# A change to a kernel

A Trainium2 kernel in Tile for eight cores. Each change is traced through the code before it is run; then its result is given, and at the end why.

## The inputs

From the reference program:

~~~python
kernel_name = 'mk_vit_tower_d1_tok_img2048_r4_2ebb69'
~~~

The reference program's inputs, by name, type and shape, before any split over the cores:

~~~text
x: bfloat16 [4, 1, 128, 128]
L0_tok_blocks: bfloat16 [512, 64]
L0_attn_w_qkv: bfloat16 [1536, 512]
L0_attn_w_proj: bfloat16 [512, 512]
L0_attn_b_proj: bfloat16 [512]
L0_ffn_up_weight: bfloat16 [2048, 512]
L0_ffn_down_weight: bfloat16 [512, 2048]
L0_ffn_up_scale: bfloat16 [2048]
L0_ffn_down_scale: bfloat16 [512]
L0_ffn_output_scale: bfloat16 [1]
~~~

## The kernel

This version passes the check below.

~~~python
import concourse.bass as bass
import concourse.tile as tile
from concourse import mybir
from concourse.libnrt import PhysicalAddress, get_dma_mask_from_physical, logical_to_physical_core_id
BF = mybir.dt.bfloat16
F32 = mybir.dt.float32
ALU = mybir.AluOpType
AF = mybir.ActivationFunctionType
AX = mybir.AxisListType
ET = mybir.EngineType
NODE = 128
def input_shard_spec():
    return {
        "x": (("core_a", "hbm"), None, None, None),
        "L0_attn_w_proj": (None, ("core_b", "hbm")),
        "L0_ffn_up_weight": (("core_b", "hbm"), None),
        "L0_ffn_down_weight": (None, ("core_b", "hbm")),
        "L0_ffn_up_scale": ("core_b",),
    }
def phys_of(arm, r):
    lg = arm.logical - arm.logical % 8 + r
    return logical_to_physical_core_id(lg, arm.node_id_4, trn_type="TRN2")
def mask_to(arm, r):
    return get_dma_mask_from_physical(arm.pa.phys, phys_of(arm, r))
def dst(arm, r, ap, sem):
    pa = PhysicalAddress.from_phys(phys_of(arm, r))
    assert pa.rid == arm.pa.rid
    return bass.Dst(ap, rid=pa.rid, pnc=pa.pnc, write_sem=sem.sem)
def send(cc, arm, r, out_ap, in_ap, sem, loc):
    pa = PhysicalAddress.from_phys(phys_of(arm, r))
    assert pa.rid == arm.pa.rid
    cc.remote_dma(out_ap, in_ap, remote_sem=sem, pid=pa.pnc, routing_id=pa.rid, dma_engine_mask=mask_to(arm, r), local_sem=loc)
def n_engines(arm, src, d):
    return bin(get_dma_mask_from_physical(phys_of(arm, src), phys_of(arm, d))).count("1")
def kernel(tc, ins, outs):
    nc = tc.nc
    with tc.sbuf_pool(name="sb", bufs=1) as sb, tc.psum_pool(name="ps", bufs=1) as ps:
        atr = sb.tile([128, 2, 2, 128], BF, name="atr")
        yrecv = sb.tile([128, 512], BF, name="yrecv")
        fin = sb.tile([128, 2, 8, 256], BF, name="fin")
        wpr = sb.tile([128, 4, 513], BF, name="wpr")
        upr = sb.tile([128, 4, 512], BF, name="upr")
        mtq = sb.tile([128, 2, 128], BF, name="mtq")
        dnr = sb.tile([128, 4, 512], BF, name="dnr")
        with tc.manual_schedule():
            with tc.collective(replica_groups=[list(range(8))],
                               shared_outs=[atr[:], yrecv[:], fin[:], wpr[:], upr[:], dnr[:], mtq[:]], sems=11) as cc:
                body(tc, nc, ins, outs, sb, ps, cc, atr, yrecv, fin, wpr, upr, dnr, mtq)
def body(tc, nc, ins, outs, sb, ps, cc, atr, yrecv, fin, wpr, upr, dnr, mtq):
    out = outs[0]
    x = ins["x"]
    blocks = ins["L0_tok_blocks"]
    w_qkv = ins["L0_attn_w_qkv"]
    w_proj = ins["L0_attn_w_proj"]
    b_proj = ins["L0_attn_b_proj"]
    up_w = ins["L0_ffn_up_weight"]
    down_w = ins["L0_ffn_down_weight"]
    up_s = ins["L0_ffn_up_scale"]
    down_s = ins["L0_ffn_down_scale"]
    out_s = ins["L0_ffn_output_scale"]
    mm, tp = nc.tensor.matmul, nc.tensor.transpose
    V, S, G = nc.vector, nc.scalar, nc.gpsimd
    s_at, s_y, s_f, s_wp, s_up, s_dn, s_loc = cc.sems[0:2], (cc.sems[2], cc.sems[9]), cc.sems[3:5], cc.sems[5], cc.sems[6], cc.sems[7], cc.sems[8]
    s_q = cc.sems[10]
    def arms():
        return tc.SwitchCoreId([ET.Pool], n=NODE)
    def trp(dt=BF):
        return ps.tile([128, 1024 if dt is BF else 512], dt, tag="tr", bufs=2, name="tr")
    sm = ps.tile([128, 512], F32, tag="sm", bufs=1, name="sm")
    def mmp():
        return ps.tile([128, 512], F32, tag="mm", bufs=5, name="mm")
    xj = sb.tile([16, 128, 8], BF, name="xj")
    b_nat = sb.tile([128, 4, 64], BF, name="b_nat")
    nc.sync.dma_start(out=b_nat[:], in_=blocks[:, :].rearrange("(c p) k -> p c k", p=128))
    S.dma_start(out=xj[:], in_=x[0, 0, :, :].rearrange("r (j b) -> j r b", b=8))
    pid = nc.sync.partition_id()
    own = nc.sync.snap((pid // 2) % 2)
    w_nat = sb.tile([128, 2, 2, 512], BF, name="w_nat")
    wq_nat = sb.tile([128, 512], BF, name="wq_nat")
    for s, o in ((1, 2), (0, 1)):
        nc.sync.dma_start(
            out=w_nat[:, s, :, :],
            in_=w_qkv[bass.ds(own * 256 + 512 * o, 256), :].rearrange("(b p) n -> p b n", p=128),
        )
    nc.sync.dma_start(out=wq_nat[:], in_=w_qkv[bass.ds(nc.sync.snap(pid % 4) * 128, 128), :])
    sc_rows = sb.tile([128, 128], BF, name="sc_rows")
    V.memset(sc_rows[:], 0.0)
    hb = nc.sync.snap(pid % 2)
    for o, k in ((4, hb), (12, nc.sync.snap(1 - hb))):
        nc.sync.dma_start(out=sc_rows[o:o + 4, :], in_=up_s[bass.ds(k * 512, 512)].rearrange("(r c) -> r c", c=128))
    wp_nat = sb.tile([128, 4, 128], BF, name="wp_nat")
    nc.sync.dma_start(out=wp_nat[:], in_=w_proj[:, :].rearrange("(b p) e -> p b e", p=128))
    up_nat = sb.tile([128, 4, 512], BF, name="up_nat")
    dn_nat = sb.tile([128, 4, 512], BF, name="dn_nat")
    for k in range(2):
        nc.sync.dma_start(out=up_nat[:, 2 * k:2 * k + 2, :], in_=up_w[k * 256:(k + 1) * 256, :].rearrange("(b p) d -> p b d", p=128))
    for k in range(1):
        nc.sync.dma_start(out=dn_nat[:, 2 * k:2 * k + 2, :], in_=down_w[k * 256:(k + 1) * 256, :].rearrange("(b p) h -> p b h", p=128))
    ds_r = sb.tile([128, 512], BF, name="ds_r")
    ds_b = sb.tile([128, 512], BF, name="ds_b")
    eps5 = sb.tile([128, 1], F32, name="eps5")
    V.memset(eps5[:], 1e-5)
    ones = sb.tile([128, 256], BF, name="ones")
    V.memset(ones[:], 1.0)
    warm = sb.tile([128, 1], F32, name="warm")
    S.activation(warm[:], eps5[:], AF.Sqrt)
    wps = mmp()
    def heat(n, w=256):
        for i in range(n):
            mm(wps[0:64, 0:w], lhsT=ones[:, 0:64], rhs=ones[:, 0:w], start=True, stop=True)
    heat(8)
    identx = sb.tile([128, 129], BF, name="identx")
    def heat2(n, w=256):
        for i in range(n):
            mm(wps[64:66, 0:w], lhsT=ones[:, 0:2], rhs=ones[:, 0:w], start=True, stop=True)
    ident = identx[:, 0:128]
    V.memset(identx[:, 128:129], 1.0 / 512.0)
    G.memset(ident, 1.0)
    G.affine_select(out=ident, in_=ident, pattern=[[-1, 128]], compare_op=ALU.is_equal, fill=0.0, base=0, channel_multiplier=1)
    ones_m = sb.tile([128, 2], BF, name="ones_m")
    V.memset(ones_m[:], 1.0 / 512.0)
    uT = sb.tile([128, 256], BF, name="uT")
    V.memset(uT[64:128, :], 0.0)
    V.memset(uT[64:67, :], 1.0)
    bcT = sb.tile([128, 512], BF, name="bcT")
    V.memset(bcT[64:128, :], 0.0)
    c64 = sb.tile([128, 1], BF, name="c64")
    V.memset(c64[:], 1.0 / 64.0)
    usq_h = sb.tile([128, 128], BF, name="usq_h")
    nmh = sb.tile([128, 2], BF, name="nmh")
    V.memset(nmh[64:128, :], 0.0)
    cs_x = sb.tile([128, 1], F32, name="cs")
    V.memset(cs_x[0:64, :], -1.0 / 32.0)
    V.memset(cs_x[64:128, :], 1.0)
    cs = cs_x[0:66, :]
    ones_mm = sb.tile([128, 128], BF, name="ones_mm")
    V.memset(ones_mm[:], 1.0 / 512.0)
    bcN = sb.tile([128, 4, 128], BF, name="bcN")
    V.memset(bcN[:, :, 66:128], 0.0)
    sgn = sb.tile([66, 2], F32, name="sgn")
    V.memset(sgn[64:66, 0:1], -1.0)
    V.memset(sgn[64:65, 0:1], 1.0)
    V.memset(sgn[64:66, 1:2], -1.0)
    V.memset(sgn[64:65, 1:2], 0.0)
    sqn = sb.tile([128, 4, 2], BF, name="sqn")
    mean_f = sb.tile([128, 1], F32, name="mean_f")
    V.memset(mean_f[:], 1.0 / 512.0)
    s1 = sb.tile([128, 2], F32, name="s1")
    v_ext = sb.tile([128, 2, 2, 132], BF, name="v_ext")
    pid_a = S.partition_id()
    own_a = S.snap((pid_a // 2) % 2)
    oth_a = S.snap(1 - own_a)
    rs_b = sb.tile([128, 128], BF, name="rs_b")
    V.memset(rs_b[:], 0.0)
    mrow = sb.tile([128, 1], BF, name="mrow")
    V.memset(mrow[:], 0.0)
    V.memset(mrow[0:4, :], 1.0 / 512.0)
    G.dma_start(out=sc_rows[0:4, :], in_=b_proj[:].rearrange("(r c) -> r c", c=128))
    os_b = sb.tile([128, 1], BF, name="os_b")
    G.dma_start(out=os_b[:], in_=out_s[:].partition_broadcast(128))
    mask = sb.tile([128, 132], BF, name="mask")
    m3 = mask[:, 0:128].rearrange("p (a b) -> p a b", a=4)
    G.memset(mask[:], 1.0)
    G.affine_select(out=m3, in_=m3, pattern=[[-32, 4], [0, 32]], compare_op=ALU.is_ge, fill=0.0, base=0, channel_multiplier=1)
    G.affine_select(out=m3, in_=m3, pattern=[[32, 4], [0, 32]], compare_op=ALU.is_ge, fill=0.0, base=31, channel_multiplier=-1)
    G.tensor_copy(mask[:, 128:132], m3[:, :, 0])
    os_f = sb.tile([128, 1], F32, name="os_f")
    rsum = sb.tile([4, 1], F32, name="rsum")
    bmean = sb.tile([128, 1], F32, name="bmean")
    bpT = sb.tile([128, 4], F32, name="bpT")
    bsq = sb.tile([128, 4, 64], F32, name="bsq")
    sqb = sb.tile([128, 4], F32, name="sqb")
    nm = sb.tile([66, 1], F32, name="nm")
    S.activation(bsq[:], b_nat[:], AF.Square, scale=0.125, accum_out=s1[:, 0:1])
    V.tensor_copy(s1[:, 1:2], s1[:, 0:1])
    V.tensor_reduce(sqb[:], bsq[:], axis=AX.X, op=ALU.add)
    p_b = [mmp(), mmp(), mmp()]
    def pb(c, w=128):
        return p_b[min(c, 2)][:, (c // 3) * 129:(c // 3) * 129 + w]
    for c in range(4):
        mm(pb(c, 129)[0:64, :], lhsT=b_nat[:, c, :], rhs=identx[:], start=True, stop=True)
    nmt = sb.tile([64, 3], F32, name="nmt")
    nmj = sb.tile([64, 4], F32, name="nmj")
    S.activation(nmj[:, 0:2], p_b[2][0:64, 128:258:129], AF.Copy, scale=1.0 / 32.0, accum_out=nmt[:, 2:3])
    for k in range(2):
        S.activation(nmt[:, k:k + 1], p_b[k][0:64, 128:129], AF.Copy, scale=1.0 / 32.0)
    heat(1, 128)
    mm(sm[64:66, 4:5], lhsT=s1[:], rhs=mean_f[:], start=True, stop=True)
    p_m = mmp()
    for c in range(4):
        mm(p_m[:, 0:64], lhsT=ones_mm[:], rhs=b_nat[:, c, :], start=(c == 0), stop=(c == 3))
    bmn = sb.tile([128, 64], F32, name="bmn")
    S.copy(bmn[:], p_m[:, 0:64])
    G.tensor_tensor(bcN[:, :, 0:64], b_nat[:], bmn[:].unsqueeze(1).to_broadcast([128, 4, 64]), op=ALU.subtract)
    heat2(1, 256)
    heat2(1, 128)
    V.tensor_copy(sqn[:, :, 0], sqb[:])
    r_a = sb.tile([66, 1], BF, name="r_a")
    V.tensor_scalar(r_a[64:66, :], sm[64:66, 4:5], sgn[64:66, 0:1], None, op0=ALU.mult)
    V.tensor_tensor(sqn[:, :, 1], sqb[:], sqn[:, :, 0], op=ALU.subtract)
    V.scalar_tensor_tensor(nm[64:66, :], sm[64:66, 4:5], sgn[64:66, 1:2], r_a[64:66, :], op0=ALU.mult, op1=ALU.subtract)
    V.tensor_scalar(nm[0:64, :], nmt[:, 0:1], nmt[:, 1:2], nmt[:, 2:3], op0=ALU.add, op1=ALU.add)
    for c in (2, 3, 0, 1):
        mm(pb(c)[64:66, :], lhsT=sqn[:, c, :], rhs=ident, start=True, stop=True)
    p_u = trp()
    for i in range(8):
        tp(p_u[:, i * 16:(i + 1) * 16], xj[:, i * 16:(i + 1) * 16, :].rearrange("p a b -> p (a b)"), ident[0:16, 0:16])
    V.tensor_scalar(bcT[0:66, 256:512].rearrange("p (c k) -> p c k", c=2), p_b[2][0:66, 0:258].rearrange("p (c k) -> p c k", c=2)[:, :, 0:128],
                    cs, nm[:], op0=ALU.mult, op1=ALU.add)
    S.activation(bcT[0:66, 0:128], p_b[0][0:66, 0:128], AF.Identity, scale=cs, bias=nm[:])
    V.tensor_scalar(bcT[0:66, 128:256], p_b[1][0:66, 0:128], cs, nm[:], op0=ALU.mult, op1=ALU.add)
    uv = uT[0:64, :].rearrange("p (t i k j) -> p t i k j", t=2, k=2, j=16)
    for t, o in ((0, own_a), (1, oth_a)):
        for k in range(2):
            S.copy(uv[:, t, :, k, :], p_u[k * 64:(k + 1) * 64, bass.ds(o * 64, 64)].rearrange("p (i j) -> p i j", j=16))
    wT = sb.tile([128, 4, 512], BF, name="wT")
    wTq = sb.tile([128, 4, 128], BF, name="wTq")
    mtq_o = sb.tile([128, 128], BF, name="mtq_o")
    def w_tp(s, p):
        for b in range(2):
            for c in range(4):
                tp(p[:, c * 256 + b * 128:c * 256 + (b + 1) * 128], w_nat[:, s, b, c * 128:(c + 1) * 128], ident)
        return p
    def w_ev(s, p):
        V.tensor_copy(wT[:, :, s * 256:(s + 1) * 256], p[:].rearrange("p (c o) -> p c o", c=4))
    xcT = sb.tile([128, 4, 256], BF, name="xcT")
    scs = sb.tile([128, 16], F32, name="scs")
    xsq = sb.tile([128, 4, 256], BF, name="xsq")
    sd1 = sb.tile([128, 2], F32, name="sd1")
    rstd1 = sb.tile([128, 2], F32, name="rstd1")
    wp_s = sb.tile([128, 1], F32, name="wp_s")
    wp_c = sb.tile([128, 513], BF, name="wp_c")
    usq = sb.tile([64, 128], F32, name="usq")
    k_sb = sb.tile([128, 2, 256], BF, name="k_sb")
    pv = w_tp(1, trp())
    w_ev(1, pv)
    for k in range(8):
        mm(sm[:, 50:51], lhsT=ones_mm[:], rhs=sqn[:, k // 2, k % 2:k % 2 + 1], start=(k == 0), stop=(k == 7))
    smn = sb.tile([128, 1], F32, name="smn")
    S.copy(smn[:], sm[:, 50:51])
    dsq = sb.tile([128, 4], F32, name="dsq")
    G.tensor_tensor(dsq[:], sqb[:], smn[:].to_broadcast([128, 4]), op=ALU.subtract)
    G.tensor_copy(bcN[:, :, 64], dsq[:])
    G.tensor_tensor(bcN[:, :, 65], dsq[:], bcN[:, :, 64], op=ALU.subtract)
    G.tensor_copy(os_f[:], os_b[:])
    px = [mmp(), mmp()]
    for c in range(4):
        mm(px[c // 2][:, (c % 2) * 256:(c % 2 + 1) * 256], lhsT=bcT[:, c * 128:(c + 1) * 128], rhs=uT[:], start=True, stop=True)
    S.copy(xcT[:, 0:2, :].rearrange("p c t -> p (c t)"), px[0][:])
    V.tensor_copy(xcT[:, 2:4, :].rearrange("p c t -> p (c t)"), px[1][:])
    pq = ps.tile([128, 1024], BF, tag="mm", bufs=5, name="mm")
    for c in range(4):
        tp(pq[:, c * 128:(c + 1) * 128], wq_nat[:, c * 128:(c + 1) * 128], ident)
    mm(sm[:, 8:24], lhsT=sc_rows[:], rhs=ident[:, 0:16], start=True, stop=True)
    S.copy(wTq[:].rearrange("p c o -> p (c o)"), pq[:, 0:512])
    S.activation(xsq[:, 0:2, :], xcT[:, 0:2, :], AF.Square)
    pk = w_tp(0, trp())
    V.tensor_copy(scs[:], sm[:, 8:24])
    w_ev(0, pk)
    def x_mm(p, t, h):
        o = t * 256
        for c in range(4):
            mm(p[:, o:o + 256], lhsT=xcT[:, c, t * 128:(t + 1) * 128], rhs=wT[:, c, h * 256:(h + 1) * 256], start=(c == 0), stop=(c == 3))
    v0, v1 = mmp(), mmp()
    x_mm(v0, 0, 1)
    for b in range(4):
        mm(sm[:, 2:3], lhsT=wp_nat[:, b, :], rhs=ones_m[:, 0:1], start=(b == 0), stop=(b == 3))
    S.activation(xsq[:, 2:4, :], xcT[:, 2:4, :], AF.Square)
    S.activation(wp_s[:], sm[:, 2:3], AF.Copy, scale=-1.0)
    S.activation(wp_c[:, 512:513], sm[:, 2:3], AF.Copy)
    p_mq = mmp()
    for c in range(4):
        mm(p_mq[:, 0:128], lhsT=bcN[:, c, :], rhs=wTq[:, c, :], start=(c == 0), stop=(c == 3))
    V.tensor_scalar(mtq_o[:], p_mq[:, 0:128], cs_x[:], None, op0=ALU.mult)
    p_wp = trp()
    for b in range(4):
        tp(p_wp[:, b * 128:(b + 1) * 128], wp_nat[:, b, :], ident)
    V.memset(dn_nat[:, 2, 0:1], 0.0)
    V.tensor_scalar(wp_c[:, 0:512], p_wp[:, 0:512], wp_s[:], None, op0=ALU.add)
    nc.sync.dma_start(out=dn_nat[:, 2:4, :], in_=down_w[256:512, :].rearrange("(b p) h -> p b h", p=128))
    nc.sync.dma_start(out=ds_r[:], in_=down_s[:].partition_broadcast(128))
    for arm in arms():
        r = arm.logical % 8
        cc.remote_dma_fused([
            bass.RemoteDMATransfer(dma_engine_mask=0xFFFF, srcs=[bass.Src(mtq_o[:])],
                                   dsts=[dst(arm, k, mtq[:, r & 1, :], s_q) for k in (r, r ^ 1)]),
        ], local_sem=s_loc)
    cc.wait_inc(s_q, 32, acquire=[mtq[:]])
    for arm in arms():
        r = arm.logical % 8
        q = r & 3
        base = r & 4
        cc.remote_dma_fused([
            bass.RemoteDMATransfer(dma_engine_mask=0xFFFF, srcs=[bass.Src(wp_c[:])],
                                   dsts=[dst(arm, base + k, wpr[:, q ^ (k & 2), :], s_wp) for k in range(4)]),
        ], local_sem=s_loc)
    cc.wait_inc(s_wp, 64, acquire=[wpr[:]])
    x_mm(v1, 1, 1)
    p_k = [mmp(), mmp()]
    def k_mm(t):
        for c in range(4):
            mm(p_k[t][:, 0:256], lhsT=xcT[:, c, t * 128:(t + 1) * 128], rhs=wT[:, c, 0:256], start=(c == 0), stop=(c == 3))
        S.activation(k_sb[:, t, :], p_k[t][:, 0:256], AF.Relu)
    for t in range(2):
        for c in range(4):
            mm(sm[:, 6 + t:7 + t], lhsT=xsq[:, c, t * 128:(t + 1) * 128], rhs=ones_m[:, 0:1], start=(c == 0), stop=(c == 3))
    var1 = sb.tile([128, 2], F32, name="var1")
    V.tensor_scalar(var1[:], sm[:, 6:8], 1e-5, None, op0=ALU.add)
    S.activation(sd1[:], var1[:], AF.Sqrt)
    r2 = sb.tile([128, 2], F32, name="r2")
    V.reciprocal(r2[:], var1[:])
    V.reciprocal(rstd1[:], sd1[:])
    sd_e = sb.tile([128, 2, 8], BF, name="sd_e")
    V.tensor_scalar(sd_e[:], sd1[:].unsqueeze(2).to_broadcast([128, 2, 8]), 1e-15, None, op0=ALU.mult)
    for g in range(2):
        G.tensor_copy(v_ext[:, :, g, 128:132], rstd1[:].unsqueeze(2).to_broadcast([128, 2, 4]))
    V.tensor_scalar(v_ext[:, 0, :, 0:128], v0[:, 0:256].rearrange("p (g e) -> p g e", g=2), r2[:, 0:1], None, op0=ALU.mult)
    S.activation(v_ext[:, 1, :, 0:128], v1[:, 256:512].rearrange("p (g e) -> p g e", g=2), AF.Copy, scale=r2[:, 1:2])
    k_mm(0)
    k_mm(1)
    G.tensor_scalar(ds_b[:], ds_r[:], os_f[:], None, op0=ALU.mult)
    qT = sb.tile([128, 2, 256], BF, name="qT")
    up_o = sb.tile([128, 4, 512], BF, name="up_o")
    dn_o = sb.tile([128, 4, 512], BF, name="dn_o")
    def up_trans(c, p):
        for j in range(4):
            tp(p[:, j * 128:(j + 1) * 128], up_nat[:, j, c * 128:(c + 1) * 128], ident)
        return c, p
    def up_ev(cp):
        S.activation(up_o[:, cp[0], :], cp[1][:, 0:512], AF.Sign)
    def mm_bf():
        return ps.tile([128, 1024], BF, tag="mm", bufs=5, name="mm")
    def dn_trans(j, p):
        for db in range(4):
            tp(p[:, db * 128:(db + 1) * 128], dn_nat[:, db, j * 128:(j + 1) * 128], ident)
        return j, p
    def dn_ev(jp):
        S.activation(dn_o[:, jp[0], :], jp[1][:, 0:512], AF.Sign)
    def dn_scale(j):
        V.tensor_tensor(dn_o[:, j, :], dn_o[:, j, :], ds_b[:], op=ALU.mult)
    def ffn_send(o, dr, sem):
        for arm in arms():
            r = arm.logical % 8
            send(cc, arm, r ^ 1, dr[:], o[:], sem, s_loc)
        cc.wait_inc(sem, 16, acquire=[dr[:]])
    vk = sb.tile([128, 2, 132], BF, name="vk")
    p_q = mmp()
    for g in range(2):
        mm(p_q[:, g * 256:(g + 1) * 256], lhsT=mtq[:, g, :], rhs=uT[:], start=True, stop=True)
    S.activation(qT[:].rearrange("p g t -> p (g t)"), p_q[:], AF.Relu)
    p_kv = mmp()
    for g in range(2):
        for t in range(2):
            mm(p_kv[:, g * 132:(g + 1) * 132], lhsT=k_sb[:, t, g * 128:(g + 1) * 128], rhs=v_ext[:, t, g, :], start=(t == 0), stop=(t == 1))
    V.tensor_tensor(vk[:], p_kv[:, 0:264].rearrange("p (g e) -> p g e", g=2), mask[:].unsqueeze(1).to_broadcast([128, 2, 132]), op=ALU.mult)
    u0 = up_trans(0, trp())
    u1 = up_trans(1, trp())
    up_ev(u0)
    at = sb.tile([128, 2, 2, 128], BF, name="at")
    for t in (1, 0):
        o = 56 + t * 8
        mm(sm[:, o:o + 8], lhsT=ident, rhs=sd_e[:, t, :], start=True, stop=False)
        for g in range(2):
            mm(sm[:, o + g * 4:o + g * 4 + 4], lhsT=qT[:, g, t * 128:(t + 1) * 128], rhs=vk[:, g, 128:132], start=False, stop=(g == 1))
    rec_f = sb.tile([128, 16], F32, name="rec_f")
    rec = sb.tile([128, 2, 2, 4, 32], BF, name="rec")
    V.reciprocal(rec_f[:], sm[:, 56:72])
    for t in (1, 0):
        V.tensor_copy(rec[:, t, :, :, :].rearrange("p g h e -> p (g h) e"), rec_f[:, t * 8:(t + 1) * 8].unsqueeze(2).to_broadcast([128, 8, 32]))
    u2 = up_trans(2, mm_bf())
    num = {}
    for t in (1, 0):
        p = mmp()
        for g in range(2):
            mm(p[:, g * 128:(g + 1) * 128], lhsT=vk[:, g, 0:128], rhs=qT[:, g, t * 128:(t + 1) * 128], start=True, stop=True)
        num[t] = p
    up_ev(u1)
    at_f = sb.tile([128, 2, 256], F32, name="at_f")
    for t in (1, 0):
        S.copy(at_f[:, t, :], num[t][:, 0:256])
    up_ev(u2)
    for t in (1, 0):
        r_ps = mmp()
        for g in range(2):
            mm(r_ps[:, g * 128:(g + 1) * 128], lhsT=rec[:, t, g, :, :].rearrange("p h e -> p (h e)"), rhs=ident, start=True, stop=True)
        V.tensor_tensor(at[:, t, :, :].rearrange("p c t -> p (c t)"), r_ps[:, 0:256], at_f[:, t, :], op=ALU.mult)
        for arm in arms():
            r = arm.logical % 8
            send(cc, arm, r ^ 2, atr[:, 1 - t, :, :], at[:, t, :, :], s_at[1 - t], s_loc)
    S.activation(usq[:], uT[0:64, 0:128], AF.Square)
    up_ev(up_trans(3, trp()))
    dn_ev(dn_trans(0, trp()))
    dn_ev(dn_trans(1, mm_bf()))
    for t in range(2):
        cc.wait_inc(s_at[t], 16, acquire=[atr[:, t, :, :]])
    V.tensor_reduce(rsum[:], sc_rows[0:4, :], axis=AX.X, op=ALU.add)
    V.tensor_scalar(rs_b[0:4, :], ones[0:4, 0:128], rsum[:], None, op0=ALU.mult)
    V.tensor_copy(usq_h[0:64, :], usq[:])
    V.tensor_tensor(usq_h[64:128, :], usq[:], usq_h[0:64, :], op=ALU.subtract)
    V.tensor_scalar(nmh[0:66, 0:1], nm[:], -1.0, None, op0=ALU.mult)
    V.scalar_tensor_tensor(nmh[0:66, 1:2], nm[:], -1.0, nmh[0:66, 0:1], op0=ALU.mult, op1=ALU.subtract)
    for j in range(2):
        dn_scale(j)
    h1cT = sb.tile([128, 4, 256], BF, name="h1cT")
    ffn_send(up_o, upr, s_up)
    hps = [mmp(), mmp(), mmp()]
    def hreg(d):
        return hps[min(d, 2)][:, (d // 3) * 256:(d // 3 + 1) * 256]
    for t in (1, 0):
        for d in range(4):
            for c in range(2):
                mm(hreg(d)[:, t * 128:(t + 1) * 128], lhsT=wpr[:, c, d * 128:(d + 1) * 128], rhs=at[:, t, c, :],
                   start=(d < 3 and c == 0 and t == 1), stop=False)
    mm(sm[:, 48:49], lhsT=rs_b[:], rhs=mrow[:], start=True, stop=True)
    dn_ev(dn_trans(2, trp()))
    dn_ev(dn_trans(3, trp()))
    V.tensor_copy(bmean[:], sm[:, 48:49])
    V.tensor_scalar(bpT[:], scs[:, 0:4], bmean[:], None, op0=ALU.subtract)
    for d in range(4):
        for c in range(2):
            mm(hreg(d), lhsT=wpr[:, 2 + c, d * 128:(d + 1) * 128], rhs=atr[:, :, c, :], start=False, stop=(c == 1 and d != 2))
    for d in range(4):
        V.scalar_tensor_tensor(h1cT[:, d, :], hreg(d), bpT[:, d:d + 1], xcT[:, d, :], op0=ALU.add, op1=ALU.add)
    for j in range(2, 4):
        dn_scale(j)
    ffn_send(dn_o, dnr, s_dn)
    st2 = sb.tile([128, 6], F32, name="st2")
    mv2 = sb.tile([128, 2], F32, name="mv2")
    sd2 = sb.tile([128, 1], F32, name="sd2")
    rstd2 = sb.tile([128, 1], F32, name="rstd2")
    h1 = sb.tile([128, 512], F32, name="h1")
    hT = sb.tile([128, 8, 256], BF, name="hT")
    def ups(k):
        o = 4 + k if k < 4 else 8 + k
        return scs[:, o:o + 1]
    def up_group(x_):
        for j in range(2):
            p = mmp()
            hj = (x_ % 2) * 2 + j
            for c in range(4):
                w = (up_o if x_ < 2 else upr)[:, c, hj * 128:(hj + 1) * 128]
                mm(p[:, 0:256], lhsT=w, rhs=h1cT[:, c, :], start=(c == 0), stop=(c == 3))
            d = hT[:, 2 * x_ + j, :]
            if j == 0:
                S.activation(d, p[:, 0:256], AF.Relu, scale=ups(2 * x_ + j))
            else:
                V.tensor_scalar(d, p[:, 0:256], ups(2 * x_ + j), 0.0, op0=ALU.mult, op1=ALU.max)
    pu = [mmp(), mmp()]
    for c in range(4):
        for h in range(4):
            mm(pu[h // 2][:, (h % 2) * 256:(h % 2 + 1) * 256], lhsT=up_o[:, c, h * 128:(h + 1) * 128], rhs=h1cT[:, c, :],
               start=(c == 0 and h % 2 == 0), stop=(c == 3 and h % 2 == 1))
    for j in range(2):
        S.activation(hT[:, j, :], pu[0][:, j * 256:(j + 1) * 256], AF.Relu, scale=ups(j))
        V.tensor_scalar(hT[:, 2 + j, :], pu[1][:, j * 256:(j + 1) * 256], ups(2 + j), 0.0, op0=ALU.mult, op1=ALU.max)
    p_h = trp()
    for c in range(4):
        tp(p_h[:, c * 128:(c + 1) * 128], h1cT[:, c, 0:128], ident)
    V.bn_stats(st2[:], p_h[:, 0:512])
    V.bn_aggr(mv2[:], st2[:])
    mt = [(usq_h[:], c64[:]), (uT[:, 0:128], nmh[:, 0:1]), (uT[:, 0:128], nmh[:, 1:2])]
    mt += [(at[:, 0, c, :] if c < 2 else atr[:, 0, c - 2, :], wpr[:, c, 512:513]) for c in range(4)]
    for i, (a, b) in enumerate(mt):
        mm(sm[:, 40:41], lhsT=a, rhs=b, start=(i == 0), stop=(i == len(mt) - 1))
    m_s = sb.tile([128, 1], F32, name="m_s")
    V.tensor_tensor(m_s[:], sm[:, 40:41], bmean[:], op=ALU.add)
    up_group(2)
    up_group(3)
    S.activation(h1[:], p_h[:, 0:512], AF.Identity, bias=m_s[:])
    S.activation(sd2[:], mv2[:, 1:2], AF.Sqrt, bias=eps5[:])
    V.reciprocal(rstd2[:], sd2[:])
    ysend = sb.tile([128, 512], BF, name="ysend")
    fsrc = sb.tile([128, 2, 256], BF, name="fsrc")
    def dw(hb):
        return (dn_o if hb < 4 else dnr)[:, hb % 4, :]
    def dn_mm(t, half, stop):
        p = mmp()
        for hb in range(8):
            mm(p[:, 0:256], lhsT=hT[:, hb, t * 128:(t + 1) * 128], rhs=dw(hb)[:, half * 256:(half + 1) * 256], start=(hb == 0), stop=(stop and hb == 7))
        return p
    for half in range(2):
        cols = slice(half * 256, (half + 1) * 256)
        p = dn_mm(1, half, True)
        S.copy(ysend[:, cols], p[:, 0:256])
        for arm in arms():
            r = arm.logical % 8
            send(cc, arm, r ^ 2, yrecv[:, cols], ysend[:, cols], s_y[half], s_loc)
        cc.wait_inc(s_y[half], 16, acquire=[yrecv[:, cols]])
    for half in range(2):
        cols = slice(half * 256, (half + 1) * 256)
        p = dn_mm(0, half, False)
        mm(p[:, 0:256], lhsT=ident, rhs=yrecv[:, cols], start=False, stop=True)
        V.scalar_tensor_tensor(fsrc[:, half, :], p[:, 0:256], rstd2[:], h1[:, cols], op0=ALU.mult, op1=ALU.add)
        for arm in arms():
            r = arm.logical % 8
            if r:
                send(cc, arm, 0, fin[:, half, (r & 4) | ((r & 1) << 1) | ((r >> 1) & 1), :], fsrc[:, half, :], s_f[half], s_loc)
            else:
                cc.wait_inc(s_f[half], sum(n_engines(arm, q, 0) for q in range(1, 8)), acquire=[fin[:, half, :, :]])
    out_v = out[:, :, :].rearrange("b (t p) d -> p (b t) d", p=128)
    for arm in tc.SwitchCoreId([ET.SP], n=NODE):
        if arm.logical % 8 == 0:
            for half in range(2):
                nc.sync.dma_start(out=out[0, 0:128, half * 256:(half + 1) * 256], in_=fsrc[:, half, :])
    for half in range(2):
        for arm in tc.SwitchCoreId([ET.SP], n=NODE):
            if arm.logical % 8 == 0:
                nc.sync.dma_start(out=out_v[:, 1:8, half * 256:(half + 1) * 256], in_=fin[:, half, 1:8, :])
    for arm in arms():
        r = arm.logical % 8
        cc.wait_inc(s_loc, 16 * 8 + (2 * n_engines(arm, r, 0) if r else 0),
                    acquire_for_writing=[mtq_o[:], wp_c[:], up_o[:], dn_o[:], at[:], ysend[:], fsrc[:]], block_collective=True)
~~~

## The check

Each version is built for the chip and then run in the instruction-level simulator with its race detector on. The run must end, and the outputs must be finite and agree with the reference within bounds. A version can fail by a data race, a semaphore race, a deadlock, NaN or inf, wrong values, a read of memory that it has not written, or a refusal by the build. The simulator fills memory that was never written with NaN and refuses most reads of bytes that still belong to an earlier tile. Tile gives a tile its slot at its first write; tiles of one tag take their slots in the order in which the code first writes them, while other ready work may be reordered; a deadlock over slots is found when the kernel is built.

## Change 1, to the kernel above

~~~diff
--- before.py
+++ after.py
@@ -234,10 +234,11 @@
     k_sb = sb.tile([128, 2, 256], BF, name="k_sb")
     pv = w_tp(1, trp())
     w_ev(1, pv)
-    for k in range(8):
-        mm(sm[:, 50:51], lhsT=ones_mm[:], rhs=sqn[:, k // 2, k % 2:k % 2 + 1], start=(k == 0), stop=(k == 7))
+    for c in range(4):
+        mm(sm[:, 50:52], lhsT=ones_mm[:], rhs=sqn[:, c, :], start=(c == 0), stop=(c == 3))
     smn = sb.tile([128, 1], F32, name="smn")
-    S.copy(smn[:], sm[:, 50:51])
+    smj = sb.tile([128, 2], F32, name="smj")
+    S.activation(smj[:], sm[:, 50:52], AF.Copy, accum_out=smn[:])
     dsq = sb.tile([128, 4], F32, name="dsq")
     G.tensor_tensor(dsq[:], sqb[:], smn[:].to_broadcast([128, 4]), op=ALU.subtract)
     G.tensor_copy(bcN[:, :, 64], dsq[:])
@@ -297,13 +298,16 @@
     cc.wait_inc(s_wp, 64, acquire=[wpr[:]])
     x_mm(v1, 1, 1)
     p_k = [mmp(), mmp()]
-    def k_mm(t):
-        for c in range(4):
+    def k_mm(t, cs_=range(4)):
+        for c in cs_:
             mm(p_k[t][:, 0:256], lhsT=xcT[:, c, t * 128:(t + 1) * 128], rhs=wT[:, c, 0:256], start=(c == 0), stop=(c == 3))
-        S.activation(k_sb[:, t, :], p_k[t][:, 0:256], AF.Relu)
+        if t:
+            S.activation(k_sb[:, t, :], p_k[t][:, 0:256], AF.Relu)
+    k_mm(0, range(2))
     for t in range(2):
         for c in range(4):
             mm(sm[:, 6 + t:7 + t], lhsT=xsq[:, c, t * 128:(t + 1) * 128], rhs=ones_m[:, 0:1], start=(c == 0), stop=(c == 3))
+    k_mm(0, range(2, 4))
     var1 = sb.tile([128, 2], F32, name="var1")
     V.tensor_scalar(var1[:], sm[:, 6:8], 1e-5, None, op0=ALU.add)
     S.activation(sd1[:], var1[:], AF.Sqrt)
@@ -316,7 +320,7 @@
         G.tensor_copy(v_ext[:, :, g, 128:132], rstd1[:].unsqueeze(2).to_broadcast([128, 2, 4]))
     V.tensor_scalar(v_ext[:, 0, :, 0:128], v0[:, 0:256].rearrange("p (g e) -> p g e", g=2), r2[:, 0:1], None, op0=ALU.mult)
     S.activation(v_ext[:, 1, :, 0:128], v1[:, 256:512].rearrange("p (g e) -> p g e", g=2), AF.Copy, scale=r2[:, 1:2])
-    k_mm(0)
+    S.activation(k_sb[:, 0, :], p_k[0][:, 0:256], AF.Relu)
     k_mm(1)
     G.tensor_scalar(ds_b[:], ds_r[:], os_f[:], None, op0=ALU.mult)
     qT = sb.tile([128, 2, 256], BF, name="qT")
@@ -387,7 +391,6 @@
         for arm in arms():
             r = arm.logical % 8
             send(cc, arm, r ^ 2, atr[:, 1 - t, :, :], at[:, t, :, :], s_at[1 - t], s_loc)
-    S.activation(usq[:], uT[0:64, 0:128], AF.Square)
     up_ev(up_trans(3, trp()))
     dn_ev(dn_trans(0, trp()))
     dn_ev(dn_trans(1, mm_bf()))
@@ -399,8 +402,6 @@
     V.tensor_tensor(usq_h[64:128, :], usq[:], usq_h[0:64, :], op=ALU.subtract)
     V.tensor_scalar(nmh[0:66, 0:1], nm[:], -1.0, None, op0=ALU.mult)
     V.scalar_tensor_tensor(nmh[0:66, 1:2], nm[:], -1.0, nmh[0:66, 0:1], op0=ALU.mult, op1=ALU.subtract)
-    for j in range(2):
-        dn_scale(j)
     h1cT = sb.tile([128, 4, 256], BF, name="h1cT")
     ffn_send(up_o, upr, s_up)
     hps = [mmp(), mmp(), mmp()]
@@ -413,15 +414,17 @@
                    start=(d < 3 and c == 0 and t == 1), stop=False)
     mm(sm[:, 48:49], lhsT=rs_b[:], rhs=mrow[:], start=True, stop=True)
     dn_ev(dn_trans(2, trp()))
-    dn_ev(dn_trans(3, trp()))
     V.tensor_copy(bmean[:], sm[:, 48:49])
     V.tensor_scalar(bpT[:], scs[:, 0:4], bmean[:], None, op0=ALU.subtract)
+    S.activation(usq[:], uT[0:64, 0:128], AF.Square)
     for d in range(4):
         for c in range(2):
             mm(hreg(d), lhsT=wpr[:, 2 + c, d * 128:(d + 1) * 128], rhs=atr[:, :, c, :], start=False, stop=(c == 1 and d != 2))
+    d3 = dn_trans(3, trp())
+    dn_ev(d3)
     for d in range(4):
         V.scalar_tensor_tensor(h1cT[:, d, :], hreg(d), bpT[:, d:d + 1], xcT[:, d, :], op0=ALU.add, op1=ALU.add)
-    for j in range(2, 4):
+    for j in range(4):
         dn_scale(j)
     ffn_send(dn_o, dnr, s_dn)
     st2 = sb.tile([128, 6], F32, name="st2")
~~~

### Trace

1. Hunks in order.
 - H1: the eight one-column matmuls into `sm[:, 50:51]` become four two-column matmuls into `sm[:, 50:52]`; new SBUF tile `smj` [128, 2] F32; `smn` is now an `accum_out`.
 - H2: `k_mm` takes a range `cs_` and evacuates only for t=1; `k_mm(0, range(2))` and `k_mm(0, range(2, 4))` go around the variance matmuls (`p_k[0]`, tag "mm"; `sm[:, 6:8]`).
 - H3: `k_mm(0)` becomes the ScalarE Relu of `p_k[0]` into `k_sb[:, 0, :]`.
 - H4: `S.activation(usq[:], uT[0:64, 0:128], AF.Square)` leaves its place after the `at` sends.
 - H5: `dn_scale(0)` and `dn_scale(1)` leave their place before `h1cT`.
 - H6: `dn_ev(dn_trans(3, trp()))` goes after the `atr` matmuls; the `usq` Square reappears after `bpT`; the scale loop becomes `range(4)`.

2. H1, the sum. Before, k = 0..7 took `sqn[:, k // 2, k % 2]`: columns (0,0), (0,1), (1,0) ... (3,1), all added into column 50. Now c = 0..3 adds `sqn[:, c, 0]` into column 50 and `sqn[:, c, 1]` into 51. The activation with `accum_out=smn[:]` adds the two fp32 results along the free dimension, so `smn` holds the same total up to rounding. The rhs `sqn[:, c, :]` is bf16 [128, 2], unit step. `smj` is fully written as the output and read by nobody. `sqn` is fully written by the two VectorE lines for columns 0 and 1, both earlier.

3. H1, the bank. Do columns 50:52 meet a live value of `sm`? The others are 4, 2, 6:8, 8:24, 40, 48 and 56:72; column 51 is free. `start=(c == 0)` clears written-bits over the bank, as the Trainium skill's PSUM page states, but data stays. Is another group open in `sm` then? The group at 4:5 is a single matmul and the groups at 8:24 and 2:3 come later, so none is open. The accumulator form with `AF.Copy` is a ScalarE instruction reading PSUM and writing SBUF, which is allowed. Closed.

4. H2, accumulation. `k_mm(0, range(2))` issues c=0 with start=True and c=1; the last half issues c=2 and c=3 with stop=True. Between them, eight matmuls go to `sm[:, 6:7]` and `sm[:, 7:8]`. Could their start clear the bits of `p_k[0]`? `sm` is tag "sm" and `p_k[0]` is tag "mm", separate tiles, and each PSUM tile is padded to a bank, so the zero regions differ. The loop in `k_mm` runs over `cs_` while `start` and `stop` test c itself, so the flags stay right. The name `cs_` does not shadow `cs` or `cs_x`.

5. H2, slots of "mm" (five). First-write order up to here: `wps`, `p_b[0..2]`, (with `p_b[2]` first or last among these makes no difference to the set), `p_m`, then `px[0]`, `px[1]`, `pq`, `v0`, `p_mq`, `v1`, `p_k[0]`, `p_k[1]`. `v1`, `p_k[0]` and `p_k[1]` follow ten earlier tiles. Writing `p_k[0]` sooner needs a slot from `px` or `pq`; those are last read by `S.copy(xcT[:, 0:2...`, `V.tensor_copy(xcT[:, 2:4...` and `S.copy(wTq...`, none of which depends on `p_k[0]`. While `p_k[0]` is held, live tiles up to `p_k[1]` in this order are at most `v0`, `p_mq`, `v1`, `p_k[0]`, `p_k[1]`: five. No cycle.

6. H3. `S.activation(k_sb[:, 0, :], p_k[0][:, 0:256], AF.Relu)` comes after all four c of t=0. `k_mm(1)` with t=1 is truthy and evacuates `k_sb[:, 1, :]`. Both halves are written before `p_kv` reads them. Closed.

7. H4 and H6, `usq`. Who writes `usq` before its first reader? `usq = sb.tile([64, 128], F32, name="usq")` only names it. After the change the only write is the Square after `V.tensor_scalar(bpT[:], ...)`. The readers are
 `V.tensor_copy(usq_h[0:64, :], usq[:])` and
 `V.tensor_tensor(usq_h[64:128, :], usq[:], usq_h[0:64, :], op=ALU.subtract)`.
Both stand just before the `nmh` lines, and the diff shows the second as an unchanged context line above `h1cT` and `ffn_send(up_o, upr, s_up)`. The Square follows those, the first `wpr` matmuls, `dn_ev(dn_trans(2, trp()))` and `bmean`.

8. Could scheduling put the write first? Dependencies are recorded in the order the code is traced, so the copy from `usq` precedes the Square as a read before a write; the ordering this gives makes the write wait for the read, not the reverse. The body also runs under `tc.manual_schedule()`. Is there another write to those bytes under that name? A search of the printed lines for `usq` gives the tile, the Square, the two reads, and `usq_h` beyond that; no memset. So the copy reads 64 x 128 fp32 that nothing wrote, and the tile does not even have a slot at that point, since the slot comes with the first write. This follows on every core and every schedule.

9. Consequences if the read were let through: `usq_h` would hold NaN, `usq_h` is lhsT in the first entry of `mt`, and `m_s` would reach `h1` and the output. That is downstream of the faulting read.

10. H5 and H6, the scales. `dn_scale(0)` and `dn_scale(1)` now run after `h1cT`; `dn_o[:, 0:2, :]` are written by `dn_ev` earlier, and `ds_b` by GpSimd earlier still. All four j are scaled before `ffn_send(dn_o, dnr, s_dn)`, so each block is scaled once and the sent data is whole. Local readers of `dn_o` in `dn_mm` come later.

11. H6, the "tr" slots (two). `dn_trans(2)` then `dn_trans(3)` then `p_h`, in the same relative order, the first two each evacuated by its own `dn_ev`. The transposes of j=3 sit between the last `hreg` matmul and its VectorE readers, in another bank. No semaphore count changes: `s_loc` still sees the same sends. Closed.

12. Weighing: the sum, the split of `k_mm`, the slots and the scales hold. The moved Square leaves `usq` read before its only write, certain on every schedule, and it is met at `V.tensor_copy(usq_h[0:64, :], usq[:])`, before any NaN can reach an output. The forecast is a failure by a read of memory never written.

Verdict before the run: it reads memory that it has not written, or goes out of bounds (chance of passing: 2 in 100).

### Result

The version read memory that it had not written, or went out of bounds.

~~~text
concourse.bass_interp.WorkerFailure: Worker process crashed during simulation: 2 (exit code 1), 3 (exit code 1), 4 (exit code 1), 5 (exit code 1), 6 (exit code 1)
Worker 2 raised RuntimeError: Attempt to read data for sbuf tensor usq_270 (id: 66) accessed memory that's uninitialized
(The other workers' errors are in this exception's `raised`, and on stderr.)
~~~

## Trying a fix

Step 7 found this fault: worker 2's unwritten `usq_270` is the tile `usq`. The two `usq_h` lines must follow the Square. Moving them below it, ahead of the matmul on `usq_h`, keeps the Square where the change put it; restoring its old place would undo that.

~~~diff
--- before.py
+++ after.py
@@ -399,6 +399,4 @@
     V.tensor_reduce(rsum[:], sc_rows[0:4, :], axis=AX.X, op=ALU.add)
     V.tensor_scalar(rs_b[0:4, :], ones[0:4, 0:128], rsum[:], None, op0=ALU.mult)
-    V.tensor_copy(usq_h[0:64, :], usq[:])
-    V.tensor_tensor(usq_h[64:128, :], usq[:], usq_h[0:64, :], op=ALU.subtract)
     V.tensor_scalar(nmh[0:66, 0:1], nm[:], -1.0, None, op0=ALU.mult)
     V.scalar_tensor_tensor(nmh[0:66, 1:2], nm[:], -1.0, nmh[0:66, 0:1], op0=ALU.mult, op1=ALU.subtract)
@@ -418,4 +416,6 @@
     V.tensor_scalar(bpT[:], scs[:, 0:4], bmean[:], None, op0=ALU.subtract)
     S.activation(usq[:], uT[0:64, 0:128], AF.Square)
+    V.tensor_copy(usq_h[0:64, :], usq[:])
+    V.tensor_tensor(usq_h[64:128, :], usq[:], usq_h[0:64, :], op=ALU.subtract)
     for d in range(4):
         for c in range(2):
~~~

The Square now writes all of `usq` before both VectorE readers, and `usq_h` is complete before the first entry of `mt`. VectorE newly waits there for ScalarE, whose preceding work needs no later VectorE instruction, so no cycle arises. No count, tile or space total changes. The remaining risk is a second fault hidden by the first in the regrouped sum, the split `k_mm` or the moved scales; the trace's arguments for these hold, so passing is likely. Chance of passing: 93 in 100.

The patched version passed the check.

The run confirms that the order Square, copy, subtraction passes with the regrouped sum, the split `k_mm` and the moved scales; it tests none of these hunks alone, and the patched version was not run on a chip. The patch cures the fault and keeps the change whole. VectorE's `h1cT` lines now queue behind the two reads and so behind the Square. By the code (not run), the reads would also do below the `h1cT` loop, before the `mt` matmuls.

## Why change 1 failed

The rule that decides is the check's own: a VectorE instruction may not read memory that was never written. Before the change, the Square stood above both readers, and their dependency on it made VectorE wait for ScalarE.

A chip would be harmed too, by the code (not run): `usq_h` would be built from whatever SBUF held, and it enters `m_s` through the first entry of `mt`, then `h1` and the output. The later Square does not rewrite `usq_h`.

The trace in hindsight. Steps 7 and 8 decided it: the one listed the write and the reads of `usq`, the other closed the escape through reordering. Recounted: the old sum has eight terms and the new one four matmuls of two columns; ten "mm" tiles come before `v1`; `sm` column 51 is unused elsewhere. Step 8's remark that the tile "does not even have a slot at that point" is an inference that the results do not test. The first run reached the simulator, so its build had found no deadlock over the slots of steps 5 and 11; it stopped at the read of `usq` and left the rest of steps 2 to 6, 10 and 11 open. The patched version keeps the lines that they cover, and its pass agrees with them, though only for all of them together.

To carry over. When a change moves the only write of a tile further down, list every read of that tile by name and check that each still follows the write; a read left above it is not rescued by scheduling.
